# A change to a kernel

A Trainium2 kernel in raw Bass. Each change is traced through the code before it is run; then its result is given, and at the end why.

## The kernel

This version passes the check below. Parts that the changes do not touch are left out, as marked.

~~~python
from contextlib import ExitStack
import concourse.bass as bass
from concourse import mybir
ALU = mybir.AluOpType
ACT = mybir.ActivationFunctionType
AX_X = mybir.AxisListType.X
F32 = mybir.dt.float32
F16 = mybir.dt.float16
BF16 = mybir.dt.bfloat16
U8 = mybir.dt.uint8
RMAX = bass.bass_isa.ReduceOp.max
RADD = bass.bass_isa.ReduceOp.add
P = 128
NSEQ, SEQ, DM = 8, 512, 512
NT = SEQ // P
KC = DM // P
NKEY, DCTX = 77, 384
# ... lines 18 to 20 left out
MH = HID // P
# ... lines 22 to 25 left out
ROUND = 12582912.0
QMAX = 127.0
XNMAX = 512.0
HSPAN = 100.0
ENGINES = ("sync", "gpsimd", "scalar", "vector", "tensor")
class Plan:
    def __init__(self, sem, name, lead, body, last, after=None):
        groups = sorted({g for _, g in lead + body + last})
        self.computed = after.computed if after else {g: sem(f"{name}_computed_{g}") for g in groups}
        self.evacuated = after.evacuated if after else {g: sem(f"{name}_evacuated_{g}") for g in groups}
# ... lines 36 to 42 left out
    def before(self, part, b, product):
        names = [n for n, _ in self.lists[part]]
        at = names.index(product)
        g = self.lists[part][at][1]
        k = sum(1 for _, x in self.lists[part][:at] if x == g)
        return self.base[g] + k if part == "lead" else self.start(b, g) + k
    def start(self, b, g):
        return self.base[g] + self.n_lead[g] + b * self.n_body[g]
    def wait_free(self, eng, part, b, product):
        n = self.before(part, b, product)
        if not (isinstance(n, int) and n == 0):
            eng.wait_ge(self.evacuated[self.group(product)], n)
    def wait_computed(self, eng, part, b, product):
        eng.wait_ge(self.computed[self.group(product)], self.before(part, b, product) + 1)
    def wait_evacuated(self, eng, part, b, product):
        eng.wait_ge(self.evacuated[self.group(product)], self.before(part, b, product) + 1)
class Space:
    def __init__(self, tensor, nbytes):
        self.tensor, self.nbytes, self.at = tensor, nbytes, 0
    def cut(self, shape, dtype, parts=P):
# ... lines 63 to 76 left out
def program(nc, d, out):
    ctx = ExitStack()
    with ctx:
        def sem(name):
            return ctx.enter_context(nc.semaphore(name))
        W_BYTES, WORK_BYTES = 57344, 78080
        x_sb = ctx.enter_context(nc.sbuf_tensor("x_sb", [P, NSEQ * NT, DM], F32))
# ... lines 84 to 86 left out
        id16 = ctx.enter_context(nc.sbuf_tensor("id16", [P, P], F16))
        idbf = ctx.enter_context(nc.sbuf_tensor("idbf", [P, P], BF16))
        id32 = ctx.enter_context(nc.sbuf_tensor("id32", [P, P], F32))
        ones = ctx.enter_context(nc.sbuf_tensor("ones", [P, P], F32))
# ... lines 91 to 93 left out
        consts = ctx.enter_context(nc.sbuf_tensor("consts", [P, 96], F32))
        psum = ctx.enter_context(nc.psum_tensor("psum", [P, 8, 512], F32))
        id_zero, id_done = sem("id_zero"), sem("id_done")
        amax_ctx = consts[:, 0:1]
        parts = {e: [] for e in ENGINES}
# ... lines 99 to 102 left out
        def bank16(i, n=1):
            return psum[:, i:i + n, :].rearrange("p b n -> p (b n)").bitcast(F16)\
                .rearrange("p (j n) -> p j n", n=P)
        def phase_start():
            x_in = sem("x_in")
            def sync(sp):
                for b in range(NSEQ):
                    sp.dma_start(x_sb[:, b * NT:(b + 1) * NT, :],
                                 d["x"][b].rearrange("(t p) n -> p t n", p=P)).then_inc(x_in, 16)
# ... lines 112 to 127 left out
        def prepare_attention(L, D, first):
            INNER = NH * D
            OC = INNER // P
            sp_w, sp_r = weights(), work()
# ... lines 132 to 140 left out
            am, top, rec = (consts[:, base + 5 * i:base + 5 * i + 5] for i in range(3))
# ... lines 142 to 144 left out
            got, scaled, tops, all_tops, recs, unit, hi, bias_mm, consts_done = (
# ... lines 146 to 181 left out
            def vector(dve):
                dve.wait_ge(got, 16 * n_loads)
                steps = [0]
                def step(ins):
                    steps[0] += 1
                    ins.then_inc(consts_done, 1)
                    dve.wait_ge(consts_done, steps[0])
                if first:
                    dve.wait_ge(bias_mm, 1)
                    step(dve.tensor_copy(qbias, psum[:, 0, 0:INNER // P]))
                    for k in range(KC):
                        dve.tensor_scalar(raw_q[:, k, :], raw_q[:, k, :], gam[:, k:k + 1], None,
                                          ALU.mult).then_inc(scaled, 1)
                    dve.wait_ge(scaled, KC)
# ... lines 196 to 198 left out
                for i, (raw, w) in enumerate(mats):
                    ins = dve.tensor_reduce(am[:, i:i + 1], flat(raw), AX_X, ALU.max, apply_absolute_value=True)
                step(ins)
                if first:
                    ins = dve.tensor_tensor(am[:, 0:1], am[:, 0:1], am[:, 4:5], ALU.max)
                else:
                    ins = dve.tensor_copy(am[:, 4:5], am[:, 0:1])
                ins.then_inc(tops, 1)
# ... lines 207 to 217 left out
                for i, (raw, w) in enumerate(mats):
                    dve.tensor_scalar(flat(raw), flat(raw), rec[:, i:i + 1], None, ALU.mult).then_inc(unit, 1)
                for i, (raw, w) in enumerate(mats):
                    dve.wait_ge(hi, i + 1)
                    ins = dve.tensor_tensor(flat(w[:, 1]), flat(raw), flat(w[:, 0]), ALU.subtract)
                step(ins)
            for e, f in zip(ENGINES, (sync, gpsimd, scalar, vector, tensor)):
                parts[e].append(f)
            return dict(wq=wq, wkv=wkv, wo=wo, qbias=qbias, sc_exp=sc_exp, sc_out=sc_out)
        def each_sequence(eng, body):
            with eng.Fori(0, NSEQ - 1) as b:
                body("body", b)
            body("last", NSEQ - 1)
        def earlier(eng, s, b, per, m, back):
            if m >= back:
                eng.wait_ge(s, b * per + m - back + 1)
            elif not isinstance(b, int) or b > 0:
                eng.wait_ge(s, b * per)
# ... lines 236 to 242 stand in the diff
                self.per_steps, self.per_rstds = (5, 2) if double else (1, 1)
                norm_counts["sequences"] += NSEQ
                norm_counts["steps"] += self.per_steps * NSEQ
                norm_counts["rstds"] += self.per_rstds * NSEQ
                self.stats = space.cut([NT, 6], F32)
# ... lines 248 to 256 stand in the diff
                c = b + self.seqs
                for t in range(NT):
                    dve.bn_stats(self.stats[:, t, :], x_sb[:, b * NT + t, :]).then_inc(self.stats_done, 1)
                dve.wait_ge(self.stats_done, c * NT + NT)
                dve.memset(self.holder, 0.0)
                for t in range(NT):
                    dve.bn_aggr(self.mv[:, t, :], self.stats[:, t, :]).then_inc(self.mv_done, 1)
            def rstds(self, pool, b):
                c, n = b + self.seqs, 0
                rstds = self.rstds0 + b * self.per_rstds
                def step(ins):
                    nonlocal n
                    n += 1
                    ins.then_inc(self.rstd_steps, 1)
                    pool.wait_ge(self.rstd_steps, self.steps0 + b * self.per_steps + n)
                pool.wait_ge(self.mv_done, c * NT + NT)
                var = self.mv[:, :, 1]
                step(pool.tensor_tensor(self.t1, var, epsilon[:], ALU.add))
                if not self.double:
                    pool.tensor_tensor(self.rstd, self.t1, neghalf[:], ALU.pow).then_inc(self.rstd_done, 1)
# ... lines 277 to 282 left out
                pool.wait_ge(self.rstd_done, rstds + 1)
                pool.tensor_tensor(self.rstd, self.t1, self.t2, ALU.mult).then_inc(self.rstd_done, 1)
            def wait_rstd(self, eng, b):
                eng.wait_ge(self.rstd_done, self.rstds0 + self.per_rstds * (b + 1))
            def normalise(self, dve, b, t):
                earlier(dve, self.xl_done, b + self.seqs, NT, t, 2)
                self.wait_rstd(dve, b)
                dve.tensor_scalar(self.xn[:, t % 2, :], x_sb[:, b * NT + t, :], self.mv[:, t, 0:1],
                                  self.rstd[:, t:t + 1], ALU.subtract, ALU.mult).then_inc(self.xn_done, 1)
            def hi(self, act, b, t):
                act.wait_ge(self.xn_done, (b + self.seqs) * NT + t + 1)
                act.activation(self.xh[:, t, :], self.xn[:, t % 2, :], ACT.Copy).then_inc(self.xh_done, 1)
            def lo(self, dve, b, t):
                dve.wait_ge(self.xh_done, (b + self.seqs) * NT + t + 1)
                dve.tensor_tensor(self.xl[:, t, :], self.xn[:, t % 2, :], self.xh[:, t, :],
                                  ALU.subtract).then_inc(self.xl_done, 1)
# ... lines 299 to 303 left out
            def turn(self, pe, b, t, into):
                pe.wait_ge(self.xl_done, (b + self.seqs) * NT + t + 1)
                for half, src in enumerate((self.xh, self.xl)):
                    for k in range(KC):
                        last = pe.transpose(into[:, half * KC + k, :], src[:, t, k * P:(k + 1) * P], id16[:])
                return last
# ... lines 310 to 312 left out
        def attention(L, D, w, lead_mask):
# ... lines 314 to 320 left out
            norm = Norm(s, double=(L == 0))
# ... lines 322 to 324 left out
            xT = s.cut([2 * KC, SEQ], F16)
# ... lines 326 to 336 left out
            xts = [("xt01", "g0"), ("xt23", "g1")]
# ... lines 338 to 354 left out
            def tensor(pe):
                def turn(part, b, seq):
                    for i, pr in enumerate(("xt01", "xt23")):
                        plan.wait_free(pe, part, b, pr)
                        for t in (2 * i, 2 * i + 1):
                            last = norm.turn(pe, seq, t, bank16(2 * i + t % 2))
                        last.then_inc(plan.computed[f"g{i}"], 1)
# ... lines 362 to 475 left out
                def store_x(part, b):
                    for i, pr in enumerate(("xt01", "xt23")):
                        plan.wait_computed(act, part, b, pr)
                        for t in (2 * i, 2 * i + 1):
                            last = act.activation(xT[:, :, t * P:(t + 1) * P], bank16(2 * i + t % 2), ACT.Copy)
                        last.then_inc(plan.evacuated[f"g{i}"], 1)
# ... lines 482 to 624 left out
        tail.at = WORK_BYTES - 12544
# ... lines 626 to 632 left out
            def sync(sp):
                sp.dma_start(m8, d["mask0"].rearrange("(t p) k -> p t k", p=P)).then_inc(mask_in, 16)
            def vector(dve):
                n = [0]
                def step(ins):
                    n[0] += 1
                    ins.then_inc(steps, 1)
                    dve.wait_ge(steps, n[0])
# ... lines 641 to 654 left out
        def prepare_ffn0():
# ... lines 656 to 758 left out
            def vector(dve):
                n = [0]
                def step(ins):
                    n[0] += 1
                    ins.then_inc(steps, 1)
                    dve.wait_ge(steps, n[0])
# ... lines 765 to 820 left out
                for c in range(KC):
                    ins = dve.tensor_scalar(diag[:, c, :], id32[:], scale[:, MH + c:MH + c + 1], None, ALU.mult)
# ... lines 823 to 838 left out
        def ffn0(w):
            s = work()
            norm = Norm(s, double=False)
            xT = s.cut([2 * KC, SEQ], F16)
# ... lines 843 to 847 left out
            z_hi, squared, sq_hi, sq_lo, added = (sem(f"ffn0_{n}") for n in
                                                  ("z_hi", "squared", "square_hi", "square_lo", "added"))
            xts = [("xt01", "x"), ("xt23", "x")]
            fcs = [(f"fc{m}", f"f{m % 4}") for m in range(MH)]
            outs = [(f"out{t}", f"o{t % 2}") for t in range(NT)]
# ... lines 853 to 855 left out
            def tensor(pe):
                def turn(part, b, seq):
# ... lines 858 to 896 left out
            def scalar(act):
                def store_x(part, b):
# ... lines 899 to 903 left out
                def body(part, b):
                    plan.wait_computed(act, part, b, "z")
                    act.activation(zs, psum[:, 7, :], ACT.Copy).then_inc(z_hi, 1)
                    for m in range(MH + 1):
                        if m < MH:
                            plan.wait_computed(act, part, b, f"fc{m}")
                            earlier(act, squared, b, MH, m, 2)
                            act.activation(r[:, m % 2, :], psum[:, 2 + m % 4, :], ACT.Relu,
                                           scale=w["hid_scale"][:, m:m + 1]).then_inc(plan.evacuated[f"f{m % 4}"], 1)
# ... lines 913 to 923 left out
            def vector(dve):
                def body(part, b):
# ... lines 926 to 944 left out
                    for t in range(NT):
                        plan.wait_computed(dve, part, b, f"out{t}")
                        if t == 0 and (not isinstance(b, int) or b > 0):
                            dve.wait_ge(added, b * NT)
                        dve.tensor_tensor(tmp[:, t, :], psum[:, 6 + t % 2, :], w["out_scale"], ALU.mult)\
                            .then_inc(plan.evacuated[f"o{t % 2}"], 1)
# ... lines 951 to 954 left out
            def gpsimd(pool):
                def body(part, b):
                    if part == "body":
                        norm.rstds(pool, b + 1)
                    for t in range(NT):
                        plan.wait_evacuated(pool, part, b, f"out{t}")
                        xt = x_sb[:, b * NT + t, :]
                        pool.tensor_tensor(xt, xt, tmp[:, t, :], ALU.add).then_inc(added, 1)
# ... lines 963 to 966 left out
        def prepare_mask1():
            s = work()
            s.at = WORK_BYTES - 12544
            row = s.cut([NSEQ, 4, NKEY], BF16)
            m8, mf = s.cut([NSEQ * NKEY], U8), s.cut([NSEQ, NKEY], F32)
            mask_in, steps = sem("mask1_in"), sem("mask1_steps")
            def sync(sp):
                sp.dma_start(m8[0:1], d["mask1"]).then_inc(mask_in, 16)
            def vector(dve):
# ... lines 976 to 979 left out
                dve.tensor_scalar(flat, flat, 1.0, -MASKED, ALU.subtract, ALU.mult).then_inc(steps, 1)
                dve.wait_ge(steps, 2)
                for h in range(4):
                    dve.tensor_copy(row[0:1, :, h, :], mf[0:1]).then_inc(steps, 1)
                dve.wait_ge(steps, 6)
            parts["sync"].append(sync)
            parts["vector"].append(vector)
            return row[0:1].rearrange("p b h k -> p (b h k)")
        def prepare_ffn1():
# ... lines 989 to 994 stand in the diff
            dq, roundc = consts[:, 92:94], consts[:, 94:95]
            got, summed, steps, all_sums = (sem(f"prep_ffn1_{n}") for n in ("loaded", "summed", "steps", "all_sums"))
            def sync(sp):
                for dst, src in ((raw1.rearrange("p (k n) -> p k n", k=KC), d["w1T"].rearrange("(k p) n -> p k n", p=P)),
                                 (raw2.rearrange("p (k n) -> p k n", k=MH), d["w2T"].rearrange("(k p) n -> p k n", p=P)),
                                 (cw, d["conv_w"].rearrange("(m p) k -> p m k", p=P)), (cb, d["conv_b"])):
                    sp.dma_start(dst, src).then_inc(got, 16)
            half_sums = sp_r.cut([4], F32)
            def scalar(act):
                act.wait_ge(got, 64)
                n = KC * HID // 2
                for i in range(4):
                    raw = (raw1, raw2)[i // 2][:, (i % 2) * n:(i % 2 + 1) * n]
                    act.activation(junk, raw, ACT.Abs, accum_out=half_sums[:, i:i + 1]).then_inc(summed, 1)
# ... lines 1009 to 1012 left out
            def vector(dve):
                n = [0]
                def step(ins):
                    n[0] += 1
                    ins.then_inc(steps, 1)
                    dve.wait_ge(steps, n[0])
                dve.memset(roundc, ROUND)
                dve.wait_ge(summed, 4)
                step(dve.tensor_reduce(sums, half_sums.rearrange("p (a b) -> p a b", a=2), AX_X, ALU.add))
                dve.wait_ge(all_sums, 1)
# ... lines 1023 to 1216 stand in the diff
                    for t in range(NT):
# ... lines 1218 to 1269 stand in the diff
            meets[0] += 1
            n = len(ENGINES) * meets[0]
            for e in ENGINES:
                def one(eng, n=n):
                    eng.drain().then_inc(met, 1)
                    eng.wait_ge(met, n)
                parts[e].append(one)
# ... lines 1277 to 1283 left out
        if d["stop"] != 1:
            w1 = prepare_ffn0()
            meet()
            ffn0(w1)
            meet()
        if d["stop"] not in (1, 2):
            w2 = prepare_attention(1, 32, False)
            row = prepare_mask1()
            meet()
            attention(1, 32, w2, row)
            meet()
        if d["stop"] not in (1, 2, 3):
            w3 = prepare_ffn1()
# ... lines 1297 to 1309 stand in the diff
            for f in parts["sync"]:
                f(sp)
        @block.gpsimd
        def _(pool):
            for f in parts["gpsimd"]:
                f(pool)
        @block.scalar
        def _(act):
            for f in parts["scalar"]:
                f(act)
        @block.vector
        def _(dve):
            for f in parts["vector"]:
                f(dve)
        @block.tensor
        def _(pe):
            for f in parts["tensor"]:
# ... lines 1327 to 1358 left out
~~~

## The check

Each version is built for the chip and then run in the instruction-level simulator with its race detector on. The run must end, and the outputs must be finite and agree with the reference within bounds. A version can fail by a data race, a semaphore race, a deadlock, NaN or inf, wrong values, a read of memory that it has not written, or a refusal by the build. The simulator fills memory that was never written with NaN and refuses most reads of bytes that still belong to an earlier tile.

## Change 1, to the kernel above

~~~diff
--- before.py
+++ after.py
@@ -236,7 +236,7 @@
         norm_sems = [sem(f"norm_{n}") for n in ("stats", "meanvar", "rstd_step", "rstd", "xn", "xh", "xl")]
         norm_counts = {"sequences": 0, "steps": 0, "rstds": 0}
         class Norm:
-            def __init__(self, space, double, split=True):
+            def __init__(self, space, double, own_tiles=True):
                 self.double = double
                 self.seqs = norm_counts["sequences"]
                 self.steps0, self.rstds0 = norm_counts["steps"], norm_counts["rstds"]
@@ -248,9 +248,9 @@
                 self.mv = space.cut([NT, 2], F32)
                 self.rstd, self.t1, self.t2 = (space.cut([NT], F32) for _ in range(3))
                 self.holder = space.cut([1], F32)
-                self.xn = space.cut([2, DM], F32)
-                self.xh = space.cut([NT, DM], F16)
-                self.xl = space.cut([NT, DM], F16) if split else None
+                if own_tiles:
+                    self.xn = space.cut([2, DM], F32)
+                    self.xh, self.xl = space.cut([NT, DM], F16), space.cut([NT, DM], F16)
                 self.stats_done, self.mv_done, self.rstd_steps, self.rstd_done, self.xn_done, self.xh_done, \
                     self.xl_done = norm_sems
             def statistics(self, dve, b):
@@ -989,6 +989,7 @@
             sp_w, sp_r = weights(), work()
             w1, w2 = sp_w.cut([KC, HID], F16), sp_w.cut([MH, DM], F16)
             cw, cb = sp_w.cut([MH, 3], F32), sp_w.cut([MH], F32)
+            space_at = sp_w.at
             junk = sp_w.cut([KC * HID // 2], BF16)
             raw1, raw2 = sp_r.cut([KC * HID], F32), sp_r.cut([KC * HID], F32)
             sums, tot, mean, rec = (consts[:, 84 + 2 * i:86 + 2 * i] for i in range(4))
@@ -1023,194 +1024,201 @@
                 step(dve.tensor_scalar(mean, tot, 1.0 / (DM * HID), 1e-5, ALU.mult, ALU.max))
                 step(dve.reciprocal(rec, mean))
                 step(dve.tensor_scalar(dq, mean, 1.0 / QMAX, None, ALU.mult))
+                step(dve.tensor_scalar(cw.rearrange("p m k -> p (m k)"), cw.rearrange("p m k -> p (m k)"),
+                                       mean[:, 0:1], None, ALU.mult))
                 for raw, w, i in ((raw1, w1, 0), (raw2, w2, 1)):
                     step(dve.tensor_scalar(raw, raw, rec[:, i:i + 1], 1.0, ALU.mult, ALU.min))
                     step(dve.tensor_scalar(raw, raw, -1.0, ROUND, ALU.max, ALU.add))
                     step(dve.tensor_scalar(w.rearrange("p a b -> p (a b)"), raw, ROUND, None, ALU.subtract))
             for e, f in zip(ENGINES[:4], (sync, gpsimd, scalar, vector)):
                 parts[e].append(f)
-            return dict(w1=w1, w2=w2, cw=cw, cb=cb, dq=dq, roundc=roundc, space=sp_w)
+            return dict(w1=w1, w2=w2, cw=cw, cb=cb, dq=dq, roundc=roundc, space_at=space_at)
         def ffn1(w):
             s, sw = work(), weights()
-            sw.at = W_BYTES - 2 * MH * SEQ - 4096 - 64
-            norm = Norm(s, double=False, split=False)
+            sw.at = w["space_at"]
+            hq = sw.cut([MH, SEQ], F16)
+            xh = sw.cut([NT, DM], F16)
+            diag_s = sw.cut([NT, P], F32)
+            norm = Norm(sw, double=False, own_tiles=False)
+            ax, sx, aa, rx, hm, hs, ho, hr = (sw.cut([NT], F32) for _ in range(8))
+            y = s.cut([MH, SEQ], F32)
             xn = s.cut([NT, DM], F32)
-            xq = sw.cut([NT, DM], F16)
-            xqT = s.cut([KC, SEQ], F16)
-            y = s.cut([MH, SEQ], F32)
-            hq = sw.cut([MH, SEQ], F16)
-            a_b, s_b = s.cut([SEQ], F32), s.cut([SEQ], F32)
-            hb = s.cut([2, SEQ + 2], F32)
-            yc, ab = s.cut([2, SEQ], F32), s.cut([2, SEQ], F32)
-            amax = s.cut([SEQ], F32)
-            diag_a, diag_s = s.cut([NT, P], F32), s.cut([NT, P], F32)
-            ax, sx, aa, rx = (s.cut([NT], F32) for _ in range(4))
-            hm, hs, ho, hr = (s.cut([NT], F32) for _ in range(4))
-            (normed, ax_done, scales, sx_done, x_up, xq_done, diag_a_done, conv1, conv2, conv3, silu, absd, maxed,
-             hm_done, hscale, diag_s_done, scaled, hq_done) = (sem(f"ffn1_{n}") for n in (
-                 "normed", "x_max", "x_scale_steps", "x_scale", "x_rounded_up", "xq", "diag_a", "conv_mid",
-                 "conv_left", "conv_right", "silu", "abs", "maxed", "h_max", "h_scale_steps", "diag_s", "y_scaled",
-                 "hq"))
-            xts = [("xt", "x"), ("A", "a")]
-            fcs = [(f"fc{m}", f"f{m % 2}") for m in range(MH)]
-            mids = [("am", "s"), ("S", "s")]
-            outs = [(f"out{t}", f"o{t % 2}") for t in range(NT)]
-            plan = Plan(sem, "ffn1", xts, fcs + xts + mids + outs, fcs + mids + outs)
+            xl = s.cut([NT, DM], F16)
+            xT = s.cut([2 * KC, SEQ], F16)
+            YC, LB, FB = 6, 2, 3
+            yc, lb, ab = s.cut([YC, SEQ], F32), s.cut([LB, SEQ], F32), s.cut([2, SEQ], F32)
+            amax, s_b = s.cut([SEQ], F32), s.cut([SEQ], F32)
+            (normed, ax_done, scales, sx_done, x_up, xd_done, xh_done, xl_done, fc_done, conv1, left, added, conv2,
+             conv3, silu, absd, maxed, misc_done, misc_free, hscale, diag_s_done, s_done, scaled, hq_done,
+             out_done, out_free) = (sem(f"ffn1_{n}") for n in (
+                 "normed", "x_max", "x_scale_steps", "x_scale", "x_rounded_up", "x_dequantised", "x_hi", "x_lo",
+                 "fc_computed", "conv_mid", "left_scaled", "conv_left_added", "conv_left", "conv_right", "silu",
+                 "abs", "maxed", "misc_computed", "misc_evacuated", "h_scale_steps", "diag_s", "s_stored",
+                 "y_scaled", "hq", "out_computed", "out_evacuated"))
             cw, cb = w["cw"], w["cb"]
+            silu_at = [max(m + 2, 5 + m * 12 // 15) for m in range(MH)]
+            round_at = [3 + m * 12 // 16 for m in range(MH)]
+            TAIL = NT
+            out_at = [5 + m * 11 // (MH - TAIL) for m in range(MH - TAIL)]
+            STEPS = MH + 3
+            def misc(b):
+                return NT if isinstance(b, int) and b == 0 else b * (NT + 2) + 2
             def tensor(pe):
-                def turn(part, b, seq):
-                    plan.wait_free(pe, part, b, "xt")
-                    pe.wait_ge(xq_done, (seq + 1) * NT)
+                def turn_x(seq, t, use):
+                    if not (isinstance(use, int) and use == 0):
+                        pe.wait_ge(misc_free, use)
+                    pe.wait_ge(xl_done, seq * NT + t + 1)
+                    for half, src in enumerate((xh, xl)):
+                        for k in range(KC):
+                            last = pe.transpose(bank16(7)[:, half * KC + k, :], src[:, t, k * P:(k + 1) * P], id16[:])
+                    last.then_inc(misc_done, 1)
+                def maxima(b):
+                    pe.wait_ge(misc_free, misc(b))
+                    pe.wait_ge(maxed, b * MH)
                     for t in range(NT):
-                        for k in range(KC):
-                            last = pe.transpose(bank16(t // 2)[:, (t % 2) * KC + k, :], xq[:, t, k * P:(k + 1) * P],
-                                                id16[:])
-                    last.then_inc(plan.computed["x"], 1)
-                    plan.wait_free(pe, part, b, "A")
-                    pe.wait_ge(diag_a_done, (seq + 1) * NT)
+                        last = pe.transpose(psum[:, 7, t * P:(t + 1) * P], amax[:, t * P:(t + 1) * P], id32[:])
+                    last.then_inc(misc_done, 1)
+                def spread(b):
+                    pe.wait_ge(misc_free, misc(b) + 1)
+                    pe.wait_ge(diag_s_done, b * NT)
                     for t in range(NT):
-                        last = pe.matmul(psum[:, 2, t * P:(t + 1) * P], ones[:], diag_a[:, t, :], start=True, stop=True)
-                    last.then_inc(plan.computed["a"], 1)
+                        last = pe.matmul(psum[:, 7, t * P:(t + 1) * P], ones[:], diag_s[:, t, :], start=True, stop=True)
+                    last.then_inc(misc_done, 1)
+                def second(b, m):
+                    if m == 0 and not (isinstance(b, int) and b == 1):
+                        pe.wait_ge(out_free, (b - 1) * NT)
+                    pe.wait_ge(hq_done, (b - 1) * MH + m + 1)
+                    for t in range(NT):
+                        ins = pe.matmul(psum[:, FB + t, :], hq[:, m, t * P:(t + 1) * P], w["w2"][:, m, :],
+                                        start=(m == 0), stop=(m == MH - 1))
+                        if m == MH - 1:
+                            ins.then_inc(out_done, 1)
                 def body(part, b):
-                    pe.wait_ge(plan.evacuated["x"], plan.start(b, "x"))
+                    pe.wait_ge(misc_free, misc(b))
                     for m in range(MH):
-                        plan.wait_free(pe, part, b, f"fc{m}")
-                        for k in range(KC):
-                            last = pe.matmul(psum[:, 3 + m % 2, :], w["w1"][:, k, m * P:(m + 1) * P], xqT[:, k, :],
-                                             start=(k == 0), stop=(k == KC - 1))
-                        last.then_inc(plan.computed[f"f{m % 2}"], 1)
-                    if part == "body":
-                        turn(part, b, b + 1)
-                    plan.wait_free(pe, part, b, "am")
-                    pe.wait_ge(maxed, (b + 1) * MH)
+                        earlier(pe, conv3, b, MH, m, FB)
+                        for n in range(2 * KC):
+                            last = pe.matmul(psum[:, m % FB, :], w["w1"][:, n % KC, m * P:(m + 1) * P], xT[:, n, :],
+                                             start=(n == 0), stop=(n == 2 * KC - 1))
+                        last.then_inc(fc_done, 1)
+                        if part != "first":
+                            if m == 1:
+                                maxima(b)
+                            if m == 2:
+                                spread(b)
+                            for c in range(MH - TAIL):
+                                if out_at[c] == m:
+                                    second(b, c)
                     for t in range(NT):
-                        last = pe.transpose(psum[:, 5, t * P:(t + 1) * P], amax[:, t * P:(t + 1) * P], id32[:])
-                    last.then_inc(plan.computed["s"], 1)
-                    plan.wait_free(pe, part, b, "S")
-                    pe.wait_ge(diag_s_done, (b + 1) * NT)
-                    for t in range(NT):
-                        last = pe.matmul(psum[:, 5, t * P:(t + 1) * P], ones[:], diag_s[:, t, :], start=True, stop=True)
-                    last.then_inc(plan.computed["s"], 1)
-                    for t in range(NT):
-                        plan.wait_free(pe, part, b, f"out{t}")
-                        for m in range(MH):
-                            if t == 0:
-                                pe.wait_ge(hq_done, b * MH + m + 1)
-                            last = pe.matmul(psum[:, 6 + t % 2, :], hq[:, m, t * P:(t + 1) * P], w["w2"][:, m, :],
-                                             start=(m == 0), stop=(m == MH - 1))
-                        last.then_inc(plan.computed[f"o{t % 2}"], 1)
-                turn("lead", 0, 0)
-                each_sequence(pe, body)
-            def quantise_x(dve, b, t):
-                dve.wait_ge(x_up, b * NT + t + 1)
-                dve.tensor_scalar(xq[:, t, :], xn[:, t, :], ROUND, None, ALU.subtract).then_inc(xq_done, 1)
-            def prepare_x(dve, b, t):
-                if not isinstance(b, int) or b > 0:
-                    dve.wait_ge(xq_done, b * NT)
-                norm.wait_rstd(dve, b)
-                dve.tensor_scalar(xn[:, t, :], x_sb[:, b * NT + t, :], norm.mv[:, t, 0:1], norm.rstd[:, t:t + 1],
-                                  ALU.subtract, ALU.mult).then_inc(normed, 1)
-                dve.wait_ge(normed, b * NT + t + 1)
-                dve.tensor_reduce(ax[:, t:t + 1], xn[:, t, :], AX_X, ALU.max, apply_absolute_value=True)\
-                    .then_inc(ax_done, 1)
-            def scale_x(dve, b):
-                n = [0]
-                def step(ins):
-                    n[0] += 1
-                    ins.then_inc(scales, 1)
-                    dve.wait_ge(scales, b * 3 + n[0])
-                dve.wait_ge(ax_done, (b + 1) * NT)
-                step(dve.tensor_scalar(ax, ax, 1e-5, None, ALU.max))
-                step(dve.reciprocal(rx, ax))
-                dve.tensor_scalar(sx, rx, QMAX, None, ALU.mult).then_inc(sx_done, 1)
-                step(dve.tensor_scalar(aa, ax, w["dq"][:, 0:1], None, ALU.mult))
+                        if part != "last":
+                            turn_x(b + 1, t, misc(b) + (0 if part == "first" else 2) + t)
+                        if part != "first":
+                            second(b, MH - TAIL + t)
                 for t in range(NT):
-                    dve.tensor_scalar(diag_a[:, t, :], id32[:], aa[:, t:t + 1], None, ALU.mult).then_inc(diag_a_done, 1)
+                    turn_x(0, t, t)
+                body("first", 0)
+                with pe.Fori(1, NSEQ - 1) as b:
+                    body("body", b)
+                body("last", NSEQ - 1)
+                maxima(NSEQ)
+                spread(NSEQ)
+                for m in range(MH):
+                    second(NSEQ, m)
             def scalar(act):
-                def round_up(b):
-                    act.wait_ge(sx_done, b + 1)
+                def round_up(seq):
+                    act.wait_ge(sx_done, seq + 1)
                     for t in range(NT):
                         act.activation(xn[:, t, :], xn[:, t, :], ACT.Identity, bias=w["roundc"],
                                        scale=sx[:, t:t + 1]).then_inc(x_up, 1)
-                def store_x(part, b):
-                    plan.wait_computed(act, part, b, "xt")
-                    for i in range(2):
-                        last = act.activation(
-                            xqT.rearrange("p k (t n) -> p t k n", t=NT)[:, 2 * i:2 * i + 2],
-                            bank16(i).rearrange("p (t k) n -> p t k n", t=2), ACT.Copy)
-                    last.then_inc(plan.evacuated["x"], 1)
-                    plan.wait_computed(act, part, b, "A")
-                    if part == "body":
-                        plan.wait_evacuated(act, part, b, f"fc{MH - 1}")
-                    act.activation(a_b, psum[:, 2, :], ACT.Copy).then_inc(plan.evacuated["a"], 1)
+                def hi(seq, t):
+                    act.wait_ge(xd_done, seq * NT + t + 1)
+                    act.activation(xh[:, t, :], xn[:, t, :], ACT.Copy).then_inc(xh_done, 1)
+                def store_x(use, t):
+                    act.wait_ge(misc_done, use + 1)
+                    act.activation(xT[:, :, t * P:(t + 1) * P], bank16(7), ACT.Copy).then_inc(misc_free, 1)
                 def body(part, b):
-                    if not isinstance(b, int) or b > 0:
-                        act.wait_ge(hq_done, b * MH)
-                    for m in range(MH + 1):
-                        if m >= 1:
-                            act.wait_ge(conv3, b * MH + m)
-                            act.activation(y[:, m - 1, :], yc[:, (m - 1) % 2, :], ACT.Silu).then_inc(silu, 1)
-                        if m < MH:
-                            plan.wait_evacuated(act, part, b, f"fc{m}")
-                            earlier(act, silu, b, MH, m, 2)
-                            act.activation(yc[:, m % 2, :], hb[:, m % 2, 1:SEQ + 1], ACT.Identity,
-                                           bias=cb[:, m:m + 1], scale=cw[:, m, 1:2]).then_inc(conv1, 1)
-                        if m >= 1:
-                            act.wait_ge(silu, b * MH + m)
-                            earlier(act, maxed, b, MH, m - 1, 2)
-                            act.activation(ab[:, (m - 1) % 2, :], y[:, m - 1, :], ACT.Abs).then_inc(absd, 1)
-                        if part == "body" and m == 12:
-                            round_up(b + 1)
-                    if part == "body":
-                        store_x(part, b)
+                    for n in range(STEPS):
+                        now = [m for m in range(MH) if silu_at[m] == n]
+                        for m in now:
+                            act.wait_ge(conv3, b * MH + m + 1)
+                            if part != "first":
+                                act.wait_ge(hq_done, (b - 1) * MH + m + 1)
+                            act.activation(y[:, m, :], yc[:, m % YC, :], ACT.Silu).then_inc(silu, 1)
+                        if n < MH:
+                            act.wait_ge(fc_done, b * MH + n + 1)
+                            earlier(act, silu, b, MH, n, YC)
+                            act.activation(yc[:, n % YC, :], psum[:, n % FB, :], ACT.Identity,
+                                           bias=cb[:, n:n + 1], scale=cw[:, n, 1:2]).then_inc(conv1, 1)
+                            if n % 2 == 0:
+                                earlier(act, added, b, MH // 2, n // 2, LB)
+                                act.activation(lb[:, n // 2 % LB, 0:SEQ - 1], psum[:, n % FB, 0:SEQ - 1], ACT.Copy,
+                                               scale=cw[:, n, 0:1]).then_inc(left, 1)
+                        for m in now:
+                            act.wait_ge(silu, b * MH + m + 1)
+                            earlier(act, maxed, b, MH, m, 2)
+                            act.activation(ab[:, m % 2, :], y[:, m, :], ACT.Abs).then_inc(absd, 1)
+                        if part != "last":
+                            if n == 10:
+                                round_up(b + 1)
+                            if n in (12, 13):
+                                hi(b + 1, 2 * (n - 12))
+                                hi(b + 1, 2 * (n - 12) + 1)
+                            if n in (MH, MH + 1):
+                                for t in (2 * (n - MH), 2 * (n - MH) + 1):
+                                    store_x(misc(b) + (0 if part == "first" else 2) + t, t)
                 round_up(0)
-                store_x("lead", 0)
-                each_sequence(act, body)
+                for t in range(NT):
+                    hi(0, t)
+                for t in range(NT):
+                    store_x(t, t)
+                body("first", 0)
+                with act.Fori(1, NSEQ - 1) as b:
+                    body("body", b)
+                body("last", NSEQ - 1)
             def vector(dve):
-                def body(part, b):
-                    if part == "body":
-                        norm.statistics(dve, b + 1)
-                    dve.wait_ge(plan.evacuated["a"], plan.start(b, "a"))
-                    for m in range(MH + 2):
-                        if m >= 2:
-                            dve.wait_ge(absd, b * MH + m - 1)
-                            if m == 2:
-                                dve.tensor_copy(amax, ab[:, 0, :]).then_inc(maxed, 1)
-                            else:
-                                dve.wait_ge(maxed, b * MH + m - 2)
-                                dve.tensor_tensor(amax, amax, ab[:, m % 2, :], ALU.max).then_inc(maxed, 1)
-                        if m > MH:
-                            continue
-                        if m >= 1:
-                            dve.wait_ge(conv1, b * MH + m)
-                            c, hh = yc[:, (m - 1) % 2, :], hb[:, (m - 1) % 2]
-                            dve.scalar_tensor_tensor(out=c, in0=hh[:, 0:SEQ], scalar=cw[:, m - 1, 0:1], in1=c,
-                                                     op0=ALU.mult, op1=ALU.add).then_inc(conv2, 1)
-                        if m < MH:
-                            plan.wait_computed(dve, part, b, f"fc{m}")
-                            earlier(dve, conv3, b, MH, m, 2)
-                            dve.tensor_tensor(hb[:, m % 2, 1:SEQ + 1], psum[:, 3 + m % 2, :], a_b, ALU.mult)\
-                                .then_inc(plan.evacuated[f"f{m % 2}"], 1)
-                        if m >= 1:
-                            dve.wait_ge(conv2, b * MH + m)
-                            dve.scalar_tensor_tensor(out=c, in0=hh[:, 2:SEQ + 2], scalar=cw[:, m - 1, 2:3], in1=c,
-                                                     op0=ALU.mult, op1=ALU.add).then_inc(conv3, 1)
-                        if part == "body":
-                            if m in (3, 5, 7, 9):
-                                prepare_x(dve, b + 1, (m - 3) // 2)
-                            if m == 11:
-                                scale_x(dve, b + 1)
-                            if m in (13, 14, 15, 16):
-                                quantise_x(dve, b + 1, m - 13)
+                def prepare_x(seq, t):
+                    if not (isinstance(seq, int) and seq == 0):
+                        dve.wait_ge(xl_done, seq * NT)
+                    norm.wait_rstd(dve, seq)
+                    dve.tensor_scalar(xn[:, t, :], x_sb[:, seq * NT + t, :], norm.mv[:, t, 0:1],
+                                      norm.rstd[:, t:t + 1], ALU.subtract, ALU.mult).then_inc(normed, 1)
+                    dve.wait_ge(normed, seq * NT + t + 1)
+                    dve.tensor_reduce(ax[:, t:t + 1], xn[:, t, :], AX_X, ALU.max, apply_absolute_value=True)\
+                        .then_inc(ax_done, 1)
+                def scale_x(seq):
+                    n = [0]
+                    def step(ins):
+                        n[0] += 1
+                        ins.then_inc(scales, 1)
+                        dve.wait_ge(scales, seq * 3 + n[0])
+                    dve.wait_ge(ax_done, (seq + 1) * NT)
+                    step(dve.tensor_scalar(ax, ax, 1e-5, None, ALU.max))
+                    step(dve.reciprocal(rx, ax))
+                    dve.tensor_scalar(sx, rx, QMAX, None, ALU.mult).then_inc(sx_done, 1)
+                    step(dve.tensor_scalar(aa, ax, 1.0 / QMAX, None, ALU.mult))
+                def dequantise_x(seq, t):
+                    dve.wait_ge(x_up, seq * NT + t + 1)
+                    dve.tensor_scalar(xn[:, t, :], xn[:, t, :], ROUND, aa[:, t:t + 1], ALU.subtract, ALU.mult)\
+                        .then_inc(xd_done, 1)
+                def maximum(b, m):
+                    dve.wait_ge(absd, b * MH + m + 1)
+                    if m == 0:
+                        if not (isinstance(b, int) and b == 0):
+                            dve.wait_ge(misc_done, misc(b) + 1)
+                        dve.tensor_copy(amax, ab[:, 0, :]).then_inc(maxed, 1)
+                    else:
+                        dve.wait_ge(maxed, b * MH + m)
+                        dve.tensor_tensor(amax, amax, ab[:, m % 2, :], ALU.max).then_inc(maxed, 1)
+                def hidden_scale(b):
                     n = [0]
                     def step(ins):
                         n[0] += 1
                         ins.then_inc(hscale, 1)
-                        dve.wait_ge(hscale, b * 4 + n[0])
-                    plan.wait_computed(dve, part, b, "am")
-                    dve.tensor_reduce(hm, psum[:, 5, :].rearrange("p (t n) -> p t n", t=NT), AX_X, ALU.max)\
-                        .then_inc(plan.evacuated["s"], 1)
-                    plan.wait_evacuated(dve, part, b, "am")
+                        dve.wait_ge(hscale, (b - 1) * 4 + n[0])
+                    dve.wait_ge(misc_done, misc(b) + 1)
+                    dve.tensor_reduce(hm, psum[:, 7, :].rearrange("p (t n) -> p t n", t=NT), AX_X, ALU.max)\
+                        .then_inc(misc_free, 1)
+                    dve.wait_ge(misc_free, misc(b) + 1)
                     step(dve.tensor_scalar(hm, hm, 1e-5, None, ALU.max))
                     step(dve.reciprocal(hr, hm))
                     step(dve.tensor_scalar(hs, hr, QMAX, None, ALU.mult))
@@ -1218,52 +1226,121 @@
                         dve.tensor_scalar(diag_s[:, t, :], id32[:], hs[:, t:t + 1], None, ALU.mult)\
                             .then_inc(diag_s_done, 1)
                     step(dve.tensor_scalar(ho, hm, w["dq"][:, 1:2], None, ALU.mult))
-                    plan.wait_computed(dve, part, b, "S")
-                    if not isinstance(b, int) or b > 0:
-                        dve.wait_ge(scaled, b * (MH // 2))
-                        dve.wait_ge(scaled_odd, b * (MH // 2))
-                    dve.tensor_copy(s_b, psum[:, 5, :]).then_inc(plan.evacuated["s"], 1)
-                    plan.wait_evacuated(dve, part, b, "S")
-                    for m in range(0, MH, 2):
-                        dve.tensor_tensor(y[:, m, :], y[:, m, :], s_b, ALU.mult).then_inc(scaled, 1)
-                        if m >= 2:
-                            round_y(dve, b, m - 2)
-                    round_y(dve, b, MH - 2)
+                def store_scales(b):
+                    dve.wait_ge(misc_done, misc(b) + 2)
+                    if not (isinstance(b, int) and b == 1):
+                        dve.wait_ge(scaled, (b - 1) * MH)
+                    dve.tensor_copy(s_b, psum[:, 7, :]).then_inc(misc_free, 1)
+                def round_y(b, m):
+                    dve.wait_ge(scaled, (b - 1) * MH + m + 1)
+                    if m == 0 and not (isinstance(b, int) and b == 1):
+                        dve.wait_ge(out_done, (b - 1) * NT)
+                    dve.tensor_scalar(hq[:, m, :], y[:, m, :], ROUND, ROUND, ALU.add, ALU.subtract).then_inc(hq_done, 1)
+                def add_to_x(b):
                     for t in range(NT):
-                        plan.wait_computed(dve, part, b, f"out{t}")
-                        xt = x_sb[:, b * NT + t, :]
-                        dve.scalar_tensor_tensor(out=xt, in0=psum[:, 6 + t % 2, :], scalar=ho[:, t:t + 1], in1=xt,
-                                                 op0=ALU.mult, op1=ALU.add).then_inc(plan.evacuated[f"o{t % 2}"], 1)
-                    dve.wait_ge(plan.evacuated["o1"], plan.before(part, b, "out3") + 1)
-                def round_y(dve, b, m):
-                    dve.wait_ge(scaled, b * (MH // 2) + m // 2 + 1)
-                    dve.tensor_scalar(hq[:, m, :], y[:, m, :], ROUND, ROUND, ALU.add, ALU.subtract).then_inc(hq_done, 1)
-                    dve.wait_ge(scaled_odd, b * (MH // 2) + m // 2 + 1)
-                    dve.tensor_scalar(hq[:, m + 1, :], y[:, m + 1, :], ROUND, ROUND, ALU.add, ALU.subtract)\
-                        .then_inc(hq_done, 1)
-                for i in range(2):
-                    dve.memset(hb[:, i, 0:1], 0.0)
-                    dve.memset(hb[:, i, SEQ + 1:SEQ + 2], 0.0).then_inc(edges, 1)
-                dve.wait_ge(edges, 2)
+                        dve.wait_ge(out_done, (b - 1) * NT + t + 1)
+                        xt = x_sb[:, (b - 1) * NT + t, :]
+                        dve.scalar_tensor_tensor(out=xt, in0=psum[:, FB + t, :], scalar=ho[:, t:t + 1], in1=xt,
+                                                 op0=ALU.mult, op1=ALU.add).then_inc(out_free, 1)
+                    dve.wait_ge(out_free, b * NT)
+                def body(part, b):
+                    for n in range(STEPS):
+                        if n < MH and n % 2 == 1:
+                            dve.wait_ge(conv1, b * MH + n + 1)
+                            c = yc[:, n % YC, 1:SEQ]
+                            dve.scalar_tensor_tensor(out=c, in0=psum[:, n % FB, 0:SEQ - 1], scalar=cw[:, n, 0:1],
+                                                     in1=c, op0=ALU.mult, op1=ALU.add).then_inc(conv2, 1)
+                        if 1 <= n <= MH:
+                            m = n - 1
+                            if m % 2 == 0:
+                                dve.wait_ge(added, b * (MH // 2) + m // 2 + 1)
+                            else:
+                                dve.wait_ge(conv2, b * (MH // 2) + m // 2 + 1)
+                            c = yc[:, m % YC, 0:SEQ - 1]
+                            dve.scalar_tensor_tensor(out=c, in0=psum[:, m % FB, 1:SEQ], scalar=cw[:, m, 2:3],
+                                                     in1=c, op0=ALU.mult, op1=ALU.add).then_inc(conv3, 1)
+                        for m in range(MH):
+                            if silu_at[m] + 1 == n:
+                                maximum(b, m)
+                        if part != "first":
+                            if n == 1:
+                                hidden_scale(b)
+                            if n == 2:
+                                store_scales(b)
+                            for m in range(MH):
+                                if round_at[m] == n:
+                                    round_y(b, m)
+                        if part != "last":
+                            if n == 3:
+                                norm.statistics(dve, b + 1)
+                            if 5 <= n < 5 + NT:
+                                prepare_x(b + 1, n - 5)
+                            if n == 9:
+                                scale_x(b + 1)
+                            if n in (11, 12):
+                                dequantise_x(b + 1, 2 * (n - 11))
+                                dequantise_x(b + 1, 2 * (n - 11) + 1)
+                    if part != "first":
+                        add_to_x(b)
                 norm.statistics(dve, 0)
                 for t in range(NT):
-                    prepare_x(dve, 0, t)
-                scale_x(dve, 0)
+                    prepare_x(0, t)
+                scale_x(0)
                 for t in range(NT):
-                    quantise_x(dve, 0, t)
-                each_sequence(dve, body)
-            scaled_odd, edges = sem("ffn1_y_scaled_odd"), sem("ffn1_edges")
+                    dequantise_x(0, t)
+                body("first", 0)
+                with dve.Fori(1, NSEQ - 1) as b:
+                    body("body", b)
+                body("last", NSEQ - 1)
+                hidden_scale(NSEQ)
+                store_scales(NSEQ)
+                for m in range(MH):
+                    round_y(NSEQ, m)
+                add_to_x(NSEQ)
             def gpsimd(pool):
+                def lo(seq, t):
+                    pool.wait_ge(xh_done, seq * NT + t + 1)
+                    pool.tensor_tensor(xl[:, t, :], xn[:, t, :], xh[:, t, :], ALU.subtract).then_inc(xl_done, 1)
+                def scale_y(b, m):
+                    if m == 0:
+                        pool.wait_ge(misc_free, misc(b) + 2)
+                        pool.wait_ge(silu, b * MH)
+                        pool.wait_ge(absd, b * MH)
+                    pool.tensor_tensor(y[:, m, :], y[:, m, :], s_b, ALU.mult).then_inc(scaled, 1)
                 def body(part, b):
-                    if part == "body":
-                        norm.rstds(pool, b + 1)
-                    plan.wait_evacuated(pool, part, b, "S")
-                    for m in range(1, MH, 2):
-                        pool.tensor_tensor(y[:, m, :], y[:, m, :], s_b, ALU.mult).then_inc(scaled_odd, 1)
+                    for n in range(STEPS):
+                        if n < MH and n % 2 == 0:
+                            pool.wait_ge(left, b * (MH // 2) + n // 2 + 1)
+                            c = yc[:, n % YC, 1:SEQ]
+                            pool.tensor_tensor(c, c, lb[:, n // 2 % LB, 0:SEQ - 1], ALU.add).then_inc(added, 1)
+                        if part != "first":
+                            for m in range(MH):
+                                if round_at[m] == n:
+                                    scale_y(b, m)
+                        if part != "last":
+                            if n == 4:
+                                norm.rstds(pool, b + 1)
+                            if n in (13, 14):
+                                lo(b + 1, 2 * (n - 13))
+                                lo(b + 1, 2 * (n - 13) + 1)
                 norm.rstds(pool, 0)
-                each_sequence(pool, body)
-            for en, f in zip(ENGINES[1:], (gpsimd, scalar, vector, tensor)):
+                for t in range(NT):
+                    lo(0, t)
+                body("first", 0)
+                with pool.Fori(1, NSEQ - 1) as b:
+                    body("body", b)
+                body("last", NSEQ - 1)
+                for m in range(MH):
+                    scale_y(NSEQ, m)
+            def sync(sp):
+                for b in range(NSEQ):
+                    sp.wait_ge(out_free, (b + 1) * NT)
+                    sp.dma_start(out[b].rearrange("(t p) n -> p t n", p=P),
+                                 x_sb[:, b * NT:(b + 1) * NT, :]).then_inc(stored, 16)
+                sp.wait_ge(stored, 16 * NSEQ)
+            for en, f in zip(ENGINES, (sync, gpsimd, scalar, vector, tensor)):
                 parts[en].append(f)
+        stored = sem("stored")
         meets = [0]
         met = sem("met")
         def meet():
@@ -1297,13 +1374,13 @@
             meet()
             ffn1(w3)
             meet()
-        stored = sem("stored")
-        def store(sp):
-            for b in range(NSEQ):
-                sp.dma_start(out[b].rearrange("(t p) n -> p t n", p=P),
-                             x_sb[:, b * NT:(b + 1) * NT, :]).then_inc(stored, 16)
-            sp.wait_ge(stored, 16 * NSEQ)
-        parts["sync"].append(store)
+        if d["stop"] in (1, 2, 3):
+            def store(sp):
+                for b in range(NSEQ):
+                    sp.dma_start(out[b].rearrange("(t p) n -> p t n", p=P),
+                                 x_sb[:, b * NT:(b + 1) * NT, :]).then_inc(stored, 16)
+                sp.wait_ge(stored, 16 * NSEQ)
+            parts["sync"].append(store)
         block = ctx.enter_context(nc.Block())
         @block.sync
         def _(sp):
~~~

### Trace

1. Hunks in order.
 - `Norm` gains `own_tiles`; with False, no xn/xh/xl.
 - `prepare_ffn1` records `space_at` before `junk` and scales `cw` by `mean[:, 0:1]`.
 - `ffn1` is rewritten. PSUM banks 0-2 serve fc (`FB = 3`), 3-6 the second product, and 7 is shared by x transposes, maxima and scale spread, counted by `misc_done`/`misc_free`. `yc` has 6 slots, `lb` 2, `ab` 2. The loop is split into first, `Fori(1, NSEQ - 1)`, last and an epilogue with index `NSEQ`.
 - Stores move into `ffn1`'s sync part; the old `store` stays for stop 1, 2 and 3.

2. Space. HID is not printed; the schedule constants (`m * 12 // 15`, `m * 12 // 16`) suggest MH = 16. On that figure the weights space is: w1 16384, w2 16384, cw 192, cb 64 = 33024; hq 16384 gives 49408; xh 4096 gives 53504; diag_s 2048 gives 55552; norm 96+32+48+4 = 180 gives 55732; eight of 16 bytes give 55860, below 57344. Work space: y 32768, xn 8192, xl 4096, xT 8192, yc 12288, lb 4096, ab 4096, amax and s_b 4096 = 77824, below 78080. Padding inside `cut` is not printed. `junk` is overlaid only after `meet()`.

3. `cw` scaling: `mean` is written by the earlier `step`, which waits, and `cw` is loaded before `act.wait_ge(got, 64)`, which precedes `summed`, on which DVE waits. The order holds.

4. fc banks. PE writes bank `m % 3` after `earlier(pe, conv3, b, MH, m, FB)`: at m = 3 this waits b*16+1, so chunk 0's last reader is done. For odd n, DVE's conv2 waits `conv1 >= n + 1`, so ACT has left the bank. For even n, ACT's conv1 and `lb` reads precede `left`, the Pool add waits `left`, and DVE's conv3 waits `added`. No two engines overlap on one bank. GpSimd touches only `yc` and `lb`, both in SBUF, so the Trainium skill's PSUM page, which bars GpSimd from PSUM, is respected.

5. SBUF slots. Is `yc` reused early? conv1 at n = 6 waits silu ≥ b*16+1, and `silu_at[0] = 5` is issued before it. `ab` slot m waits `maxed` of m-2. At m = 11 (step 13) that needs chunk 9's maximum, which DVE issues at its step 13 after conv2(13), available from ACT's conv1 earlier in ACT step 13. No cycle there. `y` chunk m is overwritten after `hq_done >= (b-1)*MH + m + 1`; DVE rounds it at `round_at`, before the corresponding ACT step.

6. x path. `round_up` waits sx_done, `dequantise_x` waits x_up, `hi` waits xd_done, `lo` waits xh_done and `turn_x` waits xl_done. `prepare_x` waits `xl_done >= seq*NT` before rewriting xn. xT is rewritten by ACT after misc_done from a transpose issued behind all of that trip's fc matmuls; the skill's TensorE page says matmuls complete in program order, so those reads are past. `xh` and `xl` are rewritten after ACT's `store_x` waits of the previous trip. These orders are carried by waits.

7. Bank 7 counts. Each use increments misc_done once on PE and misc_free once on its reader (`store_x`, the reduce in `hidden_scale`, the copy in `store_scales`). Question: does `misc(b)` equal the uses made before trip b's maxima?
 - Lead: four turn_x, uses 0-3. `misc(0)` = NT = 4. First: turn_x uses 4-7, total 8.
 - b = 1: `misc(1)` = 6+2 = 8; maxima use 8, spread use 9, turn_x uses 10-13, total 14 = `misc(2)`.
 - b = 6: `misc(6)` = 38; uses 38-43, total 44 = `misc(7)`. The Fori end is exclusive, as `each_sequence` shows by following its loop with `body("last", NSEQ - 1)`.
 - Last, b = 7: maxima use 44, spread use 45. The transposes stand under `if part != "last": turn_x(...)`, so none is made. Total 46.
 - Epilogue: `maxima(NSEQ)` begins `pe.wait_ge(misc_free, misc(b))` with b = 8, and `misc(8)` = 8*6+2 = 50.
 The available total is 8 sequences * 4 transposes + 7 * 2 = 46, against a wait for 50. The formula counts four transposes for a ninth sequence that does not exist.

8. Can anything else raise misc_free to 50? ACT's `store_x` in the body is also under `if part != "last"`, so it ends at 32 increments. DVE's `hidden_scale(8)` waits `misc_done >= misc(b) + 1` = 51, while misc_done stands at 46. The DVE increment of misc_free follows that wait. Pool's `scale_y(8, 0)` waits `misc_free >= 52`. No other printed line increments either semaphore. PE waits for misc_free at 46, DVE waits for PE, Pool waits for DVE, and sync waits `out_free >= 32` for the last sequence, with 28 reached. Nothing moves.

9. Could a fault show earlier? `amax` at b = 1 is overwritten after `misc_done >= misc(1) + 1 = 9`, so the maxima have read it. `diag_s` and `s_b` are guarded by misc(b)+2 and `scaled`; `hq` by `out_done >= (b-1)*NT`; banks 3-6 by `out_free` at m = 0. `ho` is rewritten only after `dve.wait_ge(out_free, b * NT)` in `add_to_x`. In-loop waits are met: out_at[0] = 5 follows round_at[0] = 3, and spread at m = 2 needs DVE's step 1, which needs only maxima at m = 1. Stores wait `out_free`, raised by the write to `x_sb`.

10. Ranking. The in-loop work is ordered by the quoted waits, and the counts match for trips 0 through 7. The epilogue's `misc(NSEQ)` demands four releases that no instruction gives, on every schedule. The forecast is that the run reaches the tail of the last sequence and stops with PE, DVE, Pool and sync all waiting: a deadlock.

Verdict before the run: it deadlocks (chance of passing: 3 in 100).

### Result

The version deadlocked.

~~~text
DeadlockException: Deadlock detected!
simulate(): machine quiescent with 14 timeline(s) still parked — deadlock:
  Core 0: DVE waits for PE, PE waits for DVE.
  The program has branches, so an instruction said to be still to come may never run.
  Core 0: DVE is stuck at I-4631 (TensorReduce, kernel.py:1219): ffn1_misc_computed (Sem217) is 46 and must be >= 51. PE I-9924 (Matmult, kernel.py:1079) would add 1, but comes 4 instructions after I-9920, where PE is stuck; 1 more instruction would add to it.
  Core 0: PE is stuck at I-9920 (EventS
~~~

## Trying a fix

Steps 7 and 8 found this fault: the message's ffn1_misc_computed at 46 and DVE's wait for 51 are their totals; the text on PE is cut. A repair makes `misc(NSEQ)` 46. Changing `misc` itself corrects all five epilogue waits, on PE, DVE and Pool.

~~~diff
--- before.py
+++ after.py
@@ -1063,4 +1063,6 @@
             STEPS = MH + 3
             def misc(b):
+                if isinstance(b, int) and b == NSEQ:
+                    return misc(NSEQ - 1) + 2
                 return NT if isinstance(b, int) and b == 0 else b * (NT + 2) + 2
             def tensor(pe):
~~~

`misc(8)` becomes 44 + 2 = 46, so PE's maxima proceed, DVE waits for 47, the spread becomes the 48th use, and Pool waits for 48 releases. Trips 0 to 7 keep their counts, and no space changes. The epilogue's other waits, such as `hq_done` up to 128 and `out_free` at 32, are reachable. The remaining risk is a race or a wrong value that the deadlock hid; the printed orders make that unlikely. Chance of passing: 88 in 100.

The patched version passed the check.

The pass confirms the new epilogue count and shows nothing behind the deadlock that the check catches; the patched version was not run on a chip. The patch cures the fault and gives up no overlap. "all five epilogue waits" is false: six waits call `misc` with `NSEQ`, and all six are mended. "`hq_done` up to 128" rests on a guess, MH = 16. Passing the exact count at each epilogue call would also do.

## Why change 1 failed

The rule, from the code: a wait's value must be reached by increments that do not themselves depend on that wait, through their own queue or through another engine's waits. Before the change `Plan.before` counted each product's place in its list, the last trip's list left out `xts`, and no epilogue followed. The Trainium skill's page "Debugging Trainium Hangs" names an unsatisfiable set of semaphore waits as a cause, so a chip would likely hang too.

The trace in hindsight. Steps 7 and 8 decided it, by counting the bank-7 uses really issued and then looking for any other increment.

Step 9 is false where it says "DVE's step 1, which needs only maxima at m = 1". Before `hidden_scale`, DVE's step 1 also waits for `conv1` of chunk 1 and `added` of chunk 0. Those are supplied without `spread`, so the conclusion stands.

Step 4 is false where it says "GpSimd touches only `yc` and `lb`". Pool also works on `y` and `s_b` in `scale_y`, on `xn`, `xh` and `xl` in `lo`, and on the norm tiles in `rstds`. None of these is cut from `psum`, so its conclusion stands too.

Step 2 rested on a guess, MH = 16, because HID's line is left out, and on padding in `cut` that is not printed. The patched version passes with the same buffers, which bears out the space and the in-loop ordering for the simulator only.

To carry over. When a loop is peeled into first, body, last and an epilogue, recount a closed-form semaphore target at the epilogue's index against the increments really issued, since a formula that still counts work skipped in the last trip comes out too large.
